# PSUM reuse ordering between setup and the group pipeline, and LayerNorm moments computed from the statistics records

A Trainium2 kernel in raw Bass, reviewed for correctness before it was run.

## The reference

~~~python
import numpy as np
import jax
import jax.numpy as jnp
def _softmax(x, axis=-1):
    return jax.nn.softmax(x, axis=axis)
def _gelu(x):
    return jax.nn.gelu(x, approximate=True)
def _silu(x):
    return jax.nn.silu(x)
def _sigmoid(x):
    return jax.nn.sigmoid(x)
def _layernorm(x, axis=-1, eps=1e-05):
    m = jnp.mean(x, axis=axis, keepdims=True)
    v = jnp.var(x, axis=axis, keepdims=True)
    return (x - m) / jnp.sqrt(v + eps)
def _scatter_add(tgt, idx, src, axis=0):
    return tgt.at[idx].add(src)
def _segment_sum(src, seg, n):
    return jax.ops.segment_sum(src, seg, n)
kernel_name = 'mk_seq_postln_d1_jaxref_r8_1ed4a5'
def setup_inputs(seed: int=0):
    np.random.seed(seed)
    _w = jnp.asarray
    def _L0_attn_setup():
        import jax, jax.numpy as jnp
        import numpy as np
        BATCH, SEQ, D_MODEL, STATE_DIM = (8, 256, 128, 128)
        def _cayley_circulant_eigenvalues(a_params, n):
            half_n = n // 2
            a_full = jnp.zeros((n,), dtype=a_params.dtype)
            a_full = a_full.at[1:half_n].set(a_params[:half_n - 1])
            a_full = a_full.at[half_n + 1:].set(-a_params[:half_n - 1][::-1])
            omega = jnp.fft.fft(a_full).imag
            w2 = omega * omega
            denom = 1.0 + w2
            return ((1.0 - w2) / denom + 1j * (-2.0 * omega / denom)).astype(jnp.complex64)
        key = jax.random.key(seed)
        k1, k2, k3, k4 = jax.random.split(key, 4)
        u = jax.random.normal(k1, (BATCH, SEQ, D_MODEL), dtype=jnp.float32)
        a_params = jax.random.normal(k2, (STATE_DIM // 2,), dtype=jnp.float32) * 0.1
        B_w = jax.random.normal(k3, (STATE_DIM, D_MODEL), dtype=jnp.float32) / np.sqrt(D_MODEL).astype(np.float32)
        C_w = jax.random.normal(k4, (D_MODEL, STATE_DIM), dtype=jnp.float32) / np.sqrt(STATE_DIM).astype(np.float32)
        D = jnp.zeros((D_MODEL,), dtype=jnp.float32)
        return {'u': u, 'a_params': a_params, 'B_w': B_w, 'C_w': C_w, 'D': D}
    _L0_attn_in = _L0_attn_setup()
    def _L0_ffn_setup():
        import jax, jax.numpy as jnp
        import numpy as np
        D = 128
        H = 256
        E = 8
        TOP_K = 2
        N_SHARED = 1
        B, S = (2, 128)
        key = jax.random.key(seed)
        ks = jax.random.split(key, 12)
        sc = 0.02
        return {'hidden': jax.random.normal(ks[0], (B, S, D), jnp.float32), 'router_w': jax.random.normal(ks[1], (D, E), jnp.float32) * sc, 'router_b': jnp.zeros((E,), jnp.float32), 'sw1': jax.random.normal(ks[2], (D, H), jnp.float32) * sc, 'sb1': jnp.zeros((H,), jnp.float32), 'sw2': jax.random.normal(ks[3], (H, D), jnp.float32) * sc, 'sb2': jnp.zeros((D,), jnp.float32), 'rw1': jax.random.normal(ks[4], (E, D, H), jnp.float32) * sc, 'rb1': jnp.zeros((E, H), jnp.float32), 'rw2': jax.random.normal(ks[5], (E, H, D), jnp.float32) * sc, 'rb2': jnp.zeros((E, D), jnp.float32)}
    _L0_ffn_in = _L0_ffn_setup()
    _d = {'L0_attn_u': _L0_attn_in['u'], 'L0_attn_a_params': _L0_attn_in['a_params'], 'L0_attn_B_w': _L0_attn_in['B_w'], 'L0_attn_C_w': _L0_attn_in['C_w'], 'L0_attn_D': _L0_attn_in['D'], 'L0_ffn_router_w': _L0_ffn_in['router_w'], 'L0_ffn_router_b': _L0_ffn_in['router_b'], 'L0_ffn_sw1': _L0_ffn_in['sw1'], 'L0_ffn_sb1': _L0_ffn_in['sb1'], 'L0_ffn_sw2': _L0_ffn_in['sw2'], 'L0_ffn_sb2': _L0_ffn_in['sb2'], 'L0_ffn_rw1': _L0_ffn_in['rw1'], 'L0_ffn_rb1': _L0_ffn_in['rb1'], 'L0_ffn_rw2': _L0_ffn_in['rw2'], 'L0_ffn_rb2': _L0_ffn_in['rb2']}
    _x0 = _d['L0_attn_u']
    _d['L0_attn_u'] = jax.random.normal(jax.random.fold_in(jax.random.key(seed), 1), (32, 256, 128), dtype=_x0.dtype)
    del _x0
    return _d
def reference(L0_attn_u, L0_attn_a_params, L0_attn_B_w, L0_attn_C_w, L0_attn_D, L0_ffn_router_w, L0_ffn_router_b, L0_ffn_sw1, L0_ffn_sb1, L0_ffn_sw2, L0_ffn_sb2, L0_ffn_rw1, L0_ffn_rb1, L0_ffn_rw2, L0_ffn_rb2):
    def _L0_attn_ref(u, a_params, B_w, C_w, D):
        import jax, jax.numpy as jnp
        import numpy as np
        BATCH, SEQ, D_MODEL, STATE_DIM = (8, 256, 128, 128)
        def _cayley_circulant_eigenvalues(a_params, n):
            half_n = n // 2
            a_full = jnp.zeros((n,), dtype=a_params.dtype)
            a_full = a_full.at[1:half_n].set(a_params[:half_n - 1])
            a_full = a_full.at[half_n + 1:].set(-a_params[:half_n - 1][::-1])
            omega = jnp.fft.fft(a_full).imag
            w2 = omega * omega
            denom = 1.0 + w2
            return ((1.0 - w2) / denom + 1j * (-2.0 * omega / denom)).astype(jnp.complex64)
        n = B_w.shape[0]
        lambdas = _cayley_circulant_eigenvalues(a_params, n)
        Bu = jnp.einsum('bsd,nd->bsn', u, B_w)
        def step(h, bu_t):
            Wh = jnp.fft.ifft(lambdas * jnp.fft.fft(h.astype(jnp.float32))).real.astype(h.dtype)
            h_new = Wh + bu_t
            return (h_new, h_new)
        h0 = jnp.zeros((u.shape[0], n), dtype=u.dtype)
        _, hs = jax.lax.scan(step, h0, jnp.swapaxes(Bu, 0, 1))
        y = jnp.einsum('sbn,dn->bsd', hs, C_w) + D * u
        return y
    def _L0_ffn_ref(hidden, router_w, router_b, sw1, sb1, sw2, sb2, rw1, rb1, rw2, rb2):
        import jax, jax.numpy as jnp
        import numpy as np
        D = 128
        H = 256
        E = 8
        TOP_K = 2
        N_SHARED = 1
        B, S = (2, 128)
        b, s, d = hidden.shape
        T = b * s
        flat = hidden.reshape(T, d)
        router_logits = flat @ router_w + router_b
        router_probs = jax.nn.softmax(router_logits, axis=-1)
        topk_probs, topk_idx = jax.lax.top_k(router_probs, TOP_K)
        weights = jnp.zeros_like(router_probs).at[jnp.arange(T)[:, None], topk_idx].add(topk_probs)
        sh = jax.nn.gelu(flat @ sw1 + sb1, approximate=False)
        shared_out = (sh @ sw2 + sb2) / N_SHARED
        h1 = jax.nn.gelu(jnp.einsum('td,edh->teh', flat, rw1) + rb1[None], approximate=False)
        expert_out = jnp.einsum('teh,ehd->ted', h1, rw2) + rb2[None]
        mixed = jnp.einsum('ted,te->td', expert_out, weights)
        return (shared_out + mixed).reshape(b, s, d)
    x = L0_attn_u
    x = _layernorm(x + _L0_attn_ref(x, L0_attn_a_params, L0_attn_B_w, L0_attn_C_w, L0_attn_D), axis=-1)
    x = _layernorm(x + _L0_ffn_ref(x, L0_ffn_router_w, L0_ffn_router_b, L0_ffn_sw1, L0_ffn_sb1, L0_ffn_sw2, L0_ffn_sb2, L0_ffn_rw1, L0_ffn_rb1, L0_ffn_rw2, L0_ffn_rb2), axis=-1)
    return x
_drawn_inputs = setup_inputs
def setup_inputs(seed=0):
    import zlib
    import numpy as np
    out = dict(_drawn_inputs(seed))
    spreads = {'L0_attn_D': (0.0, 0.601),
     'L0_ffn_router_b': (0.0, 0.627),
     'L0_ffn_sb1': (0.0, 0.513),
     'L0_ffn_sb2': (0.0, 0.1),
     'L0_ffn_rb1': (0.0, 0.8),
     'L0_ffn_rb2': (0.0, 0.342)}
    factors = {'L0_ffn_rw1': 6.529, 'L0_ffn_rw2': 5.848}
    for name, (base, spread) in spreads.items():
        noise = np.random.default_rng([zlib.crc32(name.encode()), seed]).standard_normal(out[name].shape)
        drawn = base * np.exp(spread * noise) if base else spread * noise
        out[name] = jnp.asarray(drawn.astype(out[name].dtype))
    for name, factor in factors.items():
        out[name] = (out[name] * factor).astype(out[name].dtype)
    return out
~~~

## The kernel before

This version failed with a data race:

~~~text
PsumBankConflict: PSUM bank conflict (core 0): PE WRITE(bank1) and the earlier DVE READ(bank1) both use PSUM bank 1, partitions 0-31, and nothing orders them: the earlier instruction is DVE instruction #3 and engine PE is only synchronized with DVE instructions through #0. Two engines may not access one 2048-byte PSUM bank within the same 32-partition quadrant at the same time, reads included and whether or not their bytes overlap (here partitions 0-127 on DVE and 0-127 on PE): the bank is one single-ported RAM per partition and the hardware does not arbitrate. On trn2 the NEFF runs to completion and NRT reports TRAINIUM_NC_ERROR_TYPE_PSUM_COLLISION (NRT_EXEC_COMPLETED_WITH_ERR, code 1004), a colliding read can return corrupted data and a colliding Activation or DVE write is mostly dropped; measured for every pairing of a PE write, an Activation read or write and a DVE read or write in one block, clean across quadrants and across banks. Order the two with a semaphore wait, or put them on different banks. (neuron-cc's scheduler fences such pairs, in a pass concourse does not run; Tile serializes the accesses to each PSUM bank.)
Prior Instruction I-2161 : DVE TensorCopy wait:S[set_pe]>=1 out=[dt.float32@lam_set+2:[[8, 128], [1, 1]]] in=[dt.float32@bank1_set:[[512, 128], [1, 1]]]  update:S[tab]++1
[cut]
~~~

~~~python
from contextlib import ExitStack
import numpy as np
import concourse.bass as bass
from concourse import mybir
F32 = mybir.dt.float32
F32R = mybir.dt.float32r
ALU = mybir.AluOpType
ACT = mybir.ActivationFunctionType
AX = mybir.AxisListType.X
P = 128
SEQ = 256
NSEQ = 32
GT = 512
NG = NSEQ * SEQ // GT
TPG = GT // P
SPG = GT // SEQ
E = 8
NX = E + 1
HB = 2
HID = HB * P
EPS = 1e-5
PEEL = 6
LAST = 14
def shape_constants():
    n = np.arange(P)
    p = np.arange(P)
    k = np.where(p <= 64, p, p - 64)
    im = p > 64
    edge = (p == 0) | (p == 64)
    ang = 2 * np.pi * np.outer(n, k) / P
    cos, sin = np.cos(ang), np.sin(ang)
    sin[:, edge] = 0
    to_basis = np.where(im, -sin, cos)
    to_turned = np.where(im, -cos, -sin)
    to_turned[:, edge] = 0
    m = np.where(edge, 1.0, 2.0)
    from_basis = np.where(im, -sin, cos) * m / P
    from_turned = np.where(im, -cos, -sin) * m / P
    from_turned[:, edge] = 0
    omega = np.zeros((P, P))
    omega[:63] = -2 * np.sin(2 * np.pi * np.outer(np.arange(1, 64), k) / P)
    omega[:, edge] = 0
    key = np.tile(E - np.arange(E), (P, 1))
    row01 = np.zeros((P, 2))
    row01[0, 0] = row01[1, 1] = 1
    parts = [to_basis, to_turned, from_basis, from_turned, np.eye(P), omega, key, row01]
    return np.ascontiguousarray(np.concatenate(parts, axis=1).astype(np.float32))
NCONST = 6 * P + E + 2
def build(nc, consts, u, a_params, B_w, C_w, D, router_w, router_b, sw1, sb1, sw2, sb2, rw1, rb1, rw2, rb2, out):
    x_d = u.rearrange("b s d -> (b s) d").rearrange("(g t p) d -> g p t d", p=P, t=TPG)
    out_d = out.rearrange("b s d -> (b s) d").rearrange("(g t p) d -> g p t d", p=P, t=TPG)
    with ExitStack() as ctx:
        def sb(name, shape, dt=F32):
            return ctx.enter_context(nc.sbuf_tensor(name, shape, dt))
        def sem(name):
            return ctx.enter_context(nc.semaphore(name))
        bank = [ctx.enter_context(nc.psum_tensor(f"bank{i}", [P, 512], F32)) for i in range(8)]
        ps_xT, ps_b1, ps_b2, ps_x1T, ps_lg = bank[0], bank[1], bank[2], bank[3], bank[4]
        ps_r = [bank[5], bank[6]]
        ps_h = bank[0:4]
        ps_y = bank[4:8]
        cst = sb("cst", [P, NCONST])
        to_basis, to_turned, from_basis, from_turned, ident, omega_m = (
            cst[:, i * P:(i + 1) * P] for i in range(6))
        first_key = cst[:, 6 * P:6 * P + E]
        row0, row1 = (cst[:, 6 * P + E + i:6 * P + E + i + 1] for i in range(2))
        bw = sb("bw", [P, P])
        cw = sb("cw", [P, P])
        cwT = sb("cwT", [P, P])
        apar = sb("apar", [64, 1])
        dcol = sb("dcol", [P, 1])
        rw = sb("rw", [P, E])
        rw_hi = sb("rw_hi", [P, E], F32R)
        rw_lo = sb("rw_lo", [P, E], F32R)
        rbias = sb("rbias", [P, E])
        g1T = sb("g1T", [P, P])
        g2T = sb("g2T", [P, P])
        m1T = sb("m1T", [P, P])
        m2T = sb("m2T", [P, P])
        skip = sb("skip", [P, P])
        lam = sb("lam", [P, 8])
        cosT = sb("cosT", [P, SEQ])
        sinT = sb("sinT", [P, SEQ])
        tmpT = sb("tmpT", [P, 2, SEQ // 2])
        w1f = sb("w1f", [P, NX, HID])
        w1_hi = sb("w1_hi", [P, NX, HID], F32R)
        w1_lo = sb("w1_lo", [P, NX, HID], F32R)
        w2 = sb("w2", [P, NX, HB, P])
        b1r = sb("b1r", [NX * HB, P])
        b1c = sb("b1c", [P, NX * HB])
        b2f = sb("b2f", [2, NX, P])
        b2h = sb("b2h", [2, NX, P])
        b2l = sb("b2l", [2, NX, P])
        b2 = sb("b2", [2, NX, P], F32R)
        ones2 = sb("ones2", [2, P], F32R)
        onesf = sb("onesf", [2, P])
        xg = [sb(f"xg{i}", [P, TPG, P]) for i in range(2)]
        uT = [sb(f"uT{i}", [P, GT]) for i in range(2)]
        z1 = sb("z1", [P, GT])
        z2 = sb("z2", [P, GT])
        run = sb("run", [P, GT])
        h = [sb(f"h{i}", [P, HB, GT]) for i in range(2)]
        hc = [h[i][:, 0, :] for i in range(2)]
        hs = [h[i][:, 1, :] for i in range(2)]
        st = sb("st", [P, TPG, 6])
        mv = sb("mv", [P, TPG, 2])
        veps = sb("veps", [P, TPG])
        lnv = sb("lnv", [P, TPG])
        rs0 = sb("rs0", [P, TPG])
        nt = sb("nt", [P, 4, TPG])
        rstd = sb("rstd", [P, TPG])
        lg = sb("lg", [P, TPG, E])
        lgs = sb("lgs", [P, TPG, E])
        ex = sb("ex", [P, TPG, E])
        pr = sb("pr", [P, TPG, E])
        pr2 = sb("pr2", [P, TPG, E])
        rt = sb("rt", [P, 4, TPG, E])
        rc = sb("rc", [P, 8, TPG])
        x1b = [sb(f"x1b{i}", [P, TPG, P]) for i in range(2)]
        xr_hi = [sb(f"xr_hi{i}", [P, GT], F32R) for i in range(2)]
        xr_lo = [sb(f"xr_lo{i}", [P, GT], F32R) for i in range(2)]
        X1 = sb("X1", [P, NG * TPG, P])
        x1_hi = sb("x1_hi", [P, NG * GT], F32R)
        x1_lo = sb("x1_lo", [P, NG * GT], F32R)
        wt = sb("wt", [P, NG * TPG, E])
        mv2 = sb("mv2", [P, NG * TPG, 2])
        veps2 = sb("veps2", [P, NG * TPG])
        lnv2 = sb("lnv2", [P, NG * TPG])
        rs02 = sb("rs02", [P, NG * TPG])
        nt2 = sb("nt2", [P, 3, NG * TPG])
        rstd2 = sb("rstd2", [P, NG * TPG])
        s_small = sem("s_small")
        s_wload = sem("s_wload")
        x_in = [sem(f"x_in{i}") for i in range(2)]
        x1_kept = [sem(f"x1_kept{i}") for i in range(2)]
        hi_kept = [sem(f"hi_kept{i}") for i in range(2)]
        lo_kept = [sem(f"lo_kept{i}") for i in range(2)]
        w_parts = sem("w_parts")
        set_pe = sem("set_pe")
        set_act = sem("set_act")
        set_dve = sem("set_dve")
        tab = sem("tab")
        xT_ps = sem("xT_ps")
        uT_sb = sem("uT_sb")
        b_ps = sem("b_ps")
        z_sb = sem("z_sb")
        run_sb = sem("run_sb")
        rot_sb = sem("rot_sb")
        r_ps = sem("r_ps")
        stats = sem("stats")
        aggr = sem("aggr")
        veps_sb = sem("veps_sb")
        lnv_sb = sem("lnv_sb")
        rs0_sb = sem("rs0_sb")
        newton = sem("newton")
        x1_sb = sem("x1_sb")
        x1T_ps = sem("x1T_ps")
        hi_sb = sem("hi_sb")
        lo_sb = sem("lo_sb")
        lg_ps = sem("lg_ps")
        lg_sb = sem("lg_sb")
        lgs_sb = sem("lgs_sb")
        lmax = sem("lmax")
        b2_step = sem("b2_step")
        ex_sb = sem("ex_sb")
        rchain = sem("rchain")
        wt_sb = sem("wt_sb")
        h_ps = sem("h_ps")
        h_sb = sem("h_sb")
        y_ps = sem("y_ps")
        acc_sb = sem("acc_sb")
        st2 = sem("st2")
        out_sb = sem("out_sb")
        out_done = sem("out_done")
        block = ctx.enter_context(nc.Block())
        def pipeline(eng, step):
            for i in range(-1, PEEL):
                step(i, i % 2)
            with eng.Fori(PEEL, LAST - 1, 2) as i:
                step(i, 0)
                step(i + 1, 1)
            for i in range(LAST, NG + 3):
                step(i, i % 2)
        def is_first(g):
            return isinstance(g, int) and g == 0
        def group(i, lag):
            g = i - lag
            return g if not isinstance(g, int) or 0 <= g < NG else None
        def reused(eng, s, g, depth, each=1):
            if not isinstance(g, int) or g >= depth:
                eng.wait_ge(s, (g - (depth - 1)) * each)
        def slot_count(g, v):
            return 8 * g + 16 - 8 * v
        def free_slot(eng, s, g, v):
            if not isinstance(g, int) or g >= 2:
                eng.wait_ge(s, slot_count(g - 2, v))
        def tile(a, n):
            return a[:, bass.ds(n, 1), :].rearrange("p o d -> p (o d)")
        @block.sync
        def _(sp):
            small = [(cst[:, :], consts), (bw[:, :], B_w), (cw[:, :], C_w),
                     (apar[:, :], a_params.rearrange("(p o) -> p o", o=1)),
                     (dcol[:, :], D.rearrange("(p o) -> p o", o=1)),
                     (rw[:, :], router_w), (rbias[:, :], router_b.partition_broadcast(P))]
            for dst, src in small:
                sp.dma_start(dst, src).then_inc(s_small, 16)
            for g in range(2):
                sp.dma_start(xg[g][:, :, :], x_d[g]).then_inc(x_in[g], 16)
            big = [(w1f[:, 0:E, :], rw1.rearrange("e d h -> d e h")), (w1f[:, E, :], sw1),
                   (b1r[0:E * HB, :], rb1.rearrange("e (b h) -> (e b) h", b=HB)),
                   (b1r[E * HB:, :], sb1.rearrange("(b h) -> b h", b=HB)),
                   (b2f[0:1, 0:E, :], rb2.unsqueeze(0)), (b2f[1:2, 0:E, :], rb2.unsqueeze(0)),
                   (b2f[0:1, E, :], sb2.unsqueeze(0)), (b2f[1:2, E, :], sb2.unsqueeze(0)),
                   (w2[:, E, :, :], sw2.rearrange("(b h) d -> h b d", b=HB))]
            for e in range(E):
                big.append((w2[:, e, :, :], rw2[e].rearrange("(b h) d -> h b d", b=HB)))
            for dst, src in big:
                sp.dma_start(dst, src).then_inc(s_wload, 16)
            def keep(g, v):
                sp.wait_ge(x1_sb, g + 1)
                sp.dma_start(X1[:, bass.ds(g * TPG, TPG), :], x1b[v][:, :, :]).then_inc(x1_kept[v], 16)
                sp.wait_ge(lo_sb, g + 1)
                sp.wait_ge(hi_sb, g + 1)
                sp.dma_start(x1_hi[:, bass.ds(g * GT, GT)].bitcast(F32), xr_hi[v][:, :].bitcast(F32)).then_inc(hi_kept[v], 16)
                sp.dma_start(x1_lo[:, bass.ds(g * GT, GT)].bitcast(F32), xr_lo[v][:, :].bitcast(F32)).then_inc(lo_kept[v], 16)
            with sp.Fori(0, NG - 3, 2) as g:
                for v in range(2):
                    sp.wait_ge(xT_ps, g + v + 1)
                    sp.dma_start(xg[v][:, :, :], x_d[bass.ds(g + v + 2, 1)].rearrange("o p t d -> (o p) t d")).then_inc(x_in[v], 16)
                    keep(g + v, v)
            for g in range(NG - 2, NG):
                keep(g, g % 2)
            with sp.Fori(0, NG) as g:
                sp.wait_ge(out_sb, g + 1)
                sp.dma_start(out_d[bass.ds(g, 1)].rearrange("o p t d -> (o p) t d"), X1[:, bass.ds(g * TPG, TPG), :]).then_inc(out_done, 16)
            sp.wait_ge(out_done, NG * 16)
        @block.tensor
        def _(pe):
            mm = pe.matmul
            pe.wait_ge(s_small, 7 * 16)
            mm(ps_b1[:, 0:1], omega_m[0:63, :], apar[0:63, :], start=True, stop=True).then_inc(set_pe, 1)
            mm(ps_b2[:, 0:P], bw[:, :], to_basis, start=True, stop=True)
            mm(ps_b2[:, P:2 * P], bw[:, :], to_turned, start=True, stop=True)
            pe.transpose(ps_b2[:, 2 * P:3 * P], cw[:, :], ident).then_inc(set_pe, 1)
            pe.wait_ge(set_act, 1)
            mm(ps_x1T[:, 0:P], from_basis, cwT[:, :], start=True, stop=True)
            mm(ps_x1T[:, P:2 * P], from_turned, cwT[:, :], start=True, stop=True).then_inc(set_pe, 1)
            pe.wait_ge(s_wload, 17 * 16)
            pe.transpose(ps_lg[:, 0:NX * HB], b1r[:, :], ident[0:NX * HB, 0:NX * HB]).then_inc(set_pe, 1)
            def step(i, v):
                g = group(i, 1)
                if g is not None:
                    w = 1 - v
                    pe.wait_ge(rot_sb, g + 1)
                    if is_first(g):
                        pe.wait_ge(set_act, 3)
                        pe.wait_ge(set_dve, 1)
                    reused(pe, x1_sb, g, 2)
                    for t in range(TPG):
                        c = slice(t * P, (t + 1) * P)
                        mm(ps_r[w][:, c], hc[w][:, c], m1T[:, :], start=True, stop=False)
                        mm(ps_r[w][:, c], hs[w][:, c], m2T[:, :], start=False, stop=False)
                        last = mm(ps_r[w][:, c], uT[w][:, c], skip[:, :], start=False, stop=True)
                    last.then_inc(r_ps, 1)
                g = group(i, 3)
                if g is not None:
                    pe.wait_ge(hi_sb, g + 1)
                    pe.wait_ge(lo_sb, g + 1)
                    if is_first(g):
                        pe.wait_ge(set_act, 4)
                        pe.wait_ge(w_parts, 2)
                    reused(pe, lg_sb, g, 1)
                    w = 1 - v
                    for t in range(TPG):
                        c = slice(t * P, (t + 1) * P)
                        o = ps_lg[:, t * E:(t + 1) * E]
                        mm(o, xr_hi[w][:, c], rw_hi[:, :], start=True, stop=False)
                        mm(o, xr_hi[w][:, c], rw_lo[:, :], start=False, stop=False)
                        last = mm(o, xr_lo[w][:, c], rw_hi[:, :], start=False, stop=True)
                    last.then_inc(lg_ps, 1)
                g = group(i, 0)
                if g is not None:
                    pe.wait_ge(uT_sb, g + 1)
                    if is_first(g):
                        pe.wait_ge(set_act, 2)
                    reused(pe, z_sb, g, 1)
                    mm(ps_b1[:, :], g1T[:, :], uT[v][:, :], start=True, stop=True)
                    mm(ps_b2[:, :], g2T[:, :], uT[v][:, :], start=True, stop=True).then_inc(b_ps, 1)
                g = group(i, 2)
                if g is not None:
                    pe.wait_ge(x1_sb, g + 1)
                    reused(pe, lo_sb, g, 1)
                    reused(pe, hi_sb, g, 1)
                    for t in range(TPG):
                        last = pe.transpose(ps_x1T[:, t * P:(t + 1) * P], x1b[v][:, t, :], ident)
                    last.then_inc(x1T_ps, 1)
                g = group(i, -1)
                if g is not None:
                    w = 1 - v
                    pe.wait_ge(x_in[w], slot_count(g, w))
                    reused(pe, uT_sb, g, 1)
                    for t in range(TPG):
                        last = pe.transpose(ps_xT[:, t * P:(t + 1) * P], xg[w][:, t, :], ident)
                    last.then_inc(xT_ps, 1)
            pipeline(pe, step)
            for s in (uT_sb, z_sb, x1_sb, hi_sb, lo_sb, lg_sb):
                pe.wait_ge(s, NG)
            for v in range(2):
                pe.wait_ge(hi_kept[v], NG * 8)
                pe.wait_ge(lo_kept[v], NG * 8)
            pe.wait_ge(w_parts, 7)
            def first_layer(g, n, k, e):
                if not isinstance(n, int) or n >= 2:
                    pe.wait_ge(h_sb, 2 * n - 2)
                xh, xl = (a[:, bass.ds(g * GT, GT)] for a in (x1_hi, x1_lo))
                for b in range(HB):
                    o = ps_h[2 * k + b][:, :]
                    c = slice(b * P, (b + 1) * P)
                    mm(o, w1_hi[:, e, c], xh, start=True, stop=False)
                    mm(o, w1_lo[:, e, c], xh, start=False, stop=False)
                    mm(o, w1_hi[:, e, c], xl, start=False, stop=True).then_inc(h_ps, 1)
            def second_layer(n, k, e):
                pe.wait_ge(h_sb, 2 * n + 2)
                if not isinstance(n, int) or n >= 2:
                    pe.wait_ge(acc_sb, n - 1)
                for t in range(TPG):
                    c = slice(t * P, (t + 1) * P)
                    o = ps_y[k][:, c]
                    mm(o, ones2[:, :], b2[:, e, :], start=True, stop=False)
                    for b in range(HB):
                        last = mm(o, h[k][:, b, c], w2[:, e, b, :], start=False, stop=b == HB - 1)
                last.then_inc(y_ps, 1)
            ORDER = [E] + list(range(E))
            first_layer(0, 0, 0, E)
            for m in range(1, 2 * NX):
                first_layer(m // NX, m, m % 2, ORDER[m % NX])
                second_layer(m - 1, (m - 1) % 2, ORDER[(m - 1) % NX])
            with pe.Fori(2, NG - 1, 2) as g:
                for m in range(2 * NX):
                    first_layer(g + m // NX, g * NX + m, m % 2, ORDER[m % NX])
                    second_layer(g * NX + (m - 1), (m - 1) % 2, ORDER[(m - 1) % NX])
            second_layer(NG * NX - 1, (NG * NX - 1) % 2, ORDER[-1])
        @block.gpsimd
        def _(pool):
            pool.wait_ge(s_small, 7 * 16)
            pool.tensor_copy(rw_hi[:, :], rw[:, :]).then_inc(w_parts, 1)
            pool.wait_ge(w_parts, 1)
            pool.tensor_tensor(rw_lo[:, :], rw[:, :], rw_hi[:, :].bitcast(F32), ALU.subtract).then_inc(w_parts, 1)
            pool.memset(onesf[:, :], 1.0).then_inc(w_parts, 1)
            pool.wait_ge(s_wload, 17 * 16)
            pool.tensor_copy(w1_hi[:, :, :], w1f[:, :, :]).then_inc(w_parts, 1)
            pool.wait_ge(w_parts, 4)
            pool.tensor_copy(ones2[:, :], onesf[:, :])
            pool.tensor_tensor(w1_lo[:, :, :], w1f[:, :, :], w1_hi[:, :, :].bitcast(F32), ALU.subtract).then_inc(w_parts, 1)
            pool.tensor_copy(b2h[:, :, :].bitcast(F32R), b2f[:, :, :]).then_inc(w_parts, 1)
            pool.wait_ge(w_parts, 6)
            pool.tensor_tensor(b2l[:, :, :], b2f[:, :, :], b2h[:, :, :], ALU.subtract).then_inc(b2_step, 1)
            pool.wait_ge(b2_step, 1)
            pool.tensor_scalar(b2l[:, :, :], b2l[:, :, :], row1[0:2, :], None, ALU.mult).then_inc(b2_step, 1)
            pool.tensor_scalar(b2h[:, :, :], b2h[:, :, :], row0[0:2, :], None, ALU.mult).then_inc(b2_step, 1)
            pool.wait_ge(b2_step, 3)
            pool.tensor_tensor(b2[:, :, :], b2h[:, :, :], b2l[:, :, :], ALU.add).then_inc(w_parts, 1)
        @block.scalar
        def _(act):
            act.wait_ge(set_pe, 2)
            act.copy(cwT[:, :], ps_b2[:, 2 * P:3 * P]).then_inc(set_act, 1)
            act.copy(g1T[:, :], ps_b2[:, 0:P])
            act.copy(g2T[:, :], ps_b2[:, P:2 * P]).then_inc(set_act, 1)
            act.wait_ge(set_pe, 3)
            act.copy(m1T[:, :], ps_x1T[:, 0:P])
            act.copy(m2T[:, :], ps_x1T[:, P:2 * P]).then_inc(set_act, 1)
            act.wait_ge(set_pe, 4)
            act.copy(b1c[:, :], ps_lg[:, 0:NX * HB]).then_inc(set_act, 1)
            def step(i, v):
                g = group(i, 1)
                if g is not None:
                    act.wait_ge(veps_sb, g + 1)
                    act.activation(lnv[:, :], veps[:, :], ACT.Ln).then_inc(lnv_sb, 1)
                    act.wait_ge(lnv_sb, g + 1)
                    reused(act, x1_sb, g, 1)
                    act.activation(rs0[:, :], lnv[:, :], ACT.Exp, scale=-0.5).then_inc(rs0_sb, 1)
                g = group(i, 3)
                if g is not None:
                    act.wait_ge(lgs_sb, g + 1)
                    reused(act, wt_sb, g, 1)
                    act.activation(ex[:, :, :], lgs[:, :, :], ACT.Exp).then_inc(ex_sb, 1)
                g = group(i, 2)
                if g is not None:
                    act.wait_ge(x1T_ps, g + 1)
                    reused(act, lg_ps, g, 2)
                    free_slot(act, hi_kept[v], g, v)
                    act.copy(xr_hi[v][:, :], ps_x1T[:, :]).then_inc(hi_sb, 1)
                g = group(i, -1)
                if g is not None:
                    act.wait_ge(xT_ps, g + 1)
                    reused(act, r_ps, g, 2)
                    act.copy(uT[1 - v][:, :], ps_xT[:, :]).then_inc(uT_sb, 1)
            pipeline(act, step)
            act.wait_ge(r_ps, NG)
            def hidden(n, k, e):
                if not isinstance(n, int) or n >= 2:
                    act.wait_ge(y_ps, n - 1)
                for b in range(HB):
                    act.wait_ge(h_ps, 2 * n + b + 1)
                    act.activation(h[k][:, b, :], ps_h[2 * k + b][:, :], ACT.Gelu,
                                   bias=b1c[:, e * HB + b:e * HB + b + 1]).then_inc(h_sb, 1)
            ORDER = [E] + list(range(E))
            for m in range(2 * NX):
                hidden(m, m % 2, ORDER[m % NX])
            with act.Fori(2, NG - 1, 2) as g:
                for m in range(2 * NX):
                    hidden(g * NX + m, m % 2, ORDER[m % NX])
            act.wait_ge(st2, 1)
            act.activation(lnv2[:, :], veps2[:, :], ACT.Ln).then_inc(lnv_sb, 1)
            act.wait_ge(lnv_sb, NG + 1)
            act.activation(rs02[:, :], lnv2[:, :], ACT.Exp, scale=-0.5).then_inc(rs0_sb, 1)
        @block.vector
        def _(dve):
            def linker(s):
                n = [0]
                def link(base, ins):
                    n[0] += 1
                    ins.then_inc(s, 1)
                    dve.wait_ge(s, base + n[0])
                return link, n
            link, _ = linker(tab)
            dve.wait_ge(s_small, 7 * 16)
            link(0, dve.tensor_scalar(lam[:, 7:8], dcol[:, :], 1.0, None, ALU.add))
            dve.tensor_scalar(skip[:, :], ident, lam[:, 7:8], None, ALU.mult).then_inc(set_dve, 1)
            dve.wait_ge(set_pe, 1)
            link(0, dve.tensor_copy(lam[:, 2:3], ps_b1[:, 0:1]))
            link(0, dve.tensor_tensor(lam[:, 3:4], lam[:, 2:3], lam[:, 2:3], ALU.mult))
            link(0, dve.tensor_scalar(lam[:, 4:5], lam[:, 3:4], 1.0, None, ALU.add))
            link(0, dve.reciprocal(lam[:, 5:6], lam[:, 4:5]))
            link(0, dve.tensor_scalar(lam[:, 6:7], lam[:, 3:4], -1.0, 1.0, ALU.mult, ALU.add))
            link(0, dve.tensor_tensor(lam[:, 0:1], lam[:, 6:7], lam[:, 5:6], ALU.mult))
            link(0, dve.tensor_scalar(lam[:, 6:7], lam[:, 2:3], -2.0, None, ALU.mult))
            link(0, dve.tensor_tensor(lam[:, 1:2], lam[:, 6:7], lam[:, 5:6], ALU.mult))
            dve.memset(cosT[:, 0:1], 1.0)
            link(0, dve.memset(sinT[:, 0:1], 0.0))
            n = 1
            while n < SEQ:
                c, s = lam[:, 0:1], lam[:, 1:2]
                dve.tensor_scalar(tmpT[:, 0, 0:n], sinT[:, 0:n], s, None, ALU.mult)
                link(0, dve.tensor_scalar(tmpT[:, 1, 0:n], cosT[:, 0:n], s, None, ALU.mult))
                dve.scalar_tensor_tensor(out=cosT[:, n:2 * n], in0=cosT[:, 0:n], scalar=c, in1=tmpT[:, 0, 0:n],
                                         op0=ALU.mult, op1=ALU.subtract)
                link(0, dve.scalar_tensor_tensor(out=sinT[:, n:2 * n], in0=sinT[:, 0:n], scalar=c,
                                                 in1=tmpT[:, 1, 0:n], op0=ALU.mult, op1=ALU.add))
                dve.tensor_tensor(lam[:, 2:3], s, s, ALU.mult)
                link(0, dve.tensor_tensor(lam[:, 3:4], c, s, ALU.mult))
                link(0, dve.scalar_tensor_tensor(out=lam[:, 0:1], in0=c, scalar=c, in1=lam[:, 2:3],
                                                 op0=ALU.mult, op1=ALU.subtract))
                link(0, dve.tensor_scalar(lam[:, 1:2], lam[:, 3:4], 2.0, None, ALU.mult))
                n *= 2
            cos2 = cosT[:, :].unsqueeze(1).to_broadcast([P, SPG, SEQ])
            sin2 = sinT[:, :].unsqueeze(1).to_broadcast([P, SPG, SEQ])
            per_e = [P, TPG, E]
            NEWTON, ROUTE = 4, 15
            T = dve.tensor_tensor
            def seqs(a):
                return a.rearrange("p (s t) -> p s t", s=SPG)
            def refine(link, base, v, y0, t, y):
                link(base, T(t[0], y0, y0, ALU.mult))
                link(base, T(t[1], v, t[0], ALU.mult))
                link(base, dve.tensor_scalar(t[2], t[1], -0.5, 1.5, ALU.mult, ALU.add))
                link(base, T(y, t[2], y0, ALU.mult))
            def step(i, v):
                g = group(i, 1)
                if g is not None:
                    w = 1 - v
                    dve.wait_ge(r_ps, g + 1)
                    for t in range(TPG):
                        last = dve.bn_stats(st[:, t, :], ps_r[w][:, t * P:(t + 1) * P])
                    last.then_inc(stats, 1)
                    dve.wait_ge(stats, g + 1)
                    for t in range(TPG):
                        last = dve.bn_aggr(mv[:, t, :], st[:, t, :])
                    last.then_inc(aggr, 1)
                    dve.wait_ge(aggr, g + 1)
                    dve.tensor_scalar(veps[:, :], mv[:, :, 1], EPS, None, ALU.add).then_inc(veps_sb, 1)
                g = group(i, 3)
                if g is not None:
                    dve.wait_ge(lg_ps, g + 1)
                    T(lg[:, :, :], ps_lg[:, 0:TPG * E].rearrange("p (t e) -> p t e", e=E),
                      rbias[:, :].unsqueeze(1).to_broadcast(per_e), ALU.add).then_inc(lg_sb, 1)
                    dve.wait_ge(lg_sb, g + 1)
                    dve.reduce_max(rc[:, 0, :], lg[:, :, :], AX).then_inc(lmax, 1)
                    dve.wait_ge(lmax, g + 1)
                    T(lgs[:, :, :], lg[:, :, :], rc[:, 0, :].unsqueeze(2).to_broadcast(per_e),
                      ALU.subtract).then_inc(lgs_sb, 1)
                g = group(i, 0)
                if g is not None:
                    dve.wait_ge(b_ps, g + 1)
                    T(seqs(z1[:, :]), seqs(ps_b1[:, :]), cos2, ALU.mult)
                    T(seqs(z2[:, :]), seqs(ps_b2[:, :]), sin2, ALU.mult).then_inc(z_sb, 1)
                    dve.wait_ge(z_sb, g + 1)
                    for q in range(SPG):
                        c = slice(q * SEQ, (q + 1) * SEQ)
                        last = dve.tensor_tensor_scan(run[:, c], z1[:, c], z2[:, c], 0.0, op0=ALU.add, op1=ALU.add)
                    last.then_inc(run_sb, 1)
                    dve.wait_ge(run_sb, g + 1)
                    reused(dve, r_ps, g, 2)
                    T(seqs(hc[v]), seqs(run[:, :]), cos2, ALU.mult)
                    T(seqs(hs[v]), seqs(run[:, :]), sin2, ALU.mult).then_inc(rot_sb, 1)
                g = group(i, 2)
                if g is not None:
                    dve.wait_ge(x1T_ps, g + 1)
                    dve.wait_ge(hi_sb, g + 1)
                    reused(dve, lg_ps, g, 2)
                    free_slot(dve, lo_kept[v], g, v)
                    T(xr_lo[v][:, :], ps_x1T[:, :], xr_hi[v][:, :].bitcast(F32), ALU.subtract).then_inc(lo_sb, 1)
                g = group(i, 1)
                if g is not None:
                    w = 1 - v
                    dve.wait_ge(rs0_sb, g + 1)
                    link, n = linker(newton)
                    refine(link, g * NEWTON, veps[:, :], rs0[:, :], [nt[:, k, :] for k in range(3)], rstd[:, :])
                    assert n[0] == NEWTON
                    reused(dve, x1T_ps, g, 2)
                    free_slot(dve, x1_kept[w], g, w)
                    for t in range(TPG):
                        last = dve.tensor_scalar(x1b[w][:, t, :], ps_r[w][:, t * P:(t + 1) * P], mv[:, t, 0:1],
                                                 rstd[:, t:t + 1], ALU.subtract, ALU.mult)
                    last.then_inc(x1_sb, 1)
                g = group(i, 3)
                if g is not None:
                    dve.wait_ge(ex_sb, g + 1)
                    link, n = linker(rchain)
                    base = g * ROUTE
                    def over_e(a):
                        return a.unsqueeze(2).to_broadcast(per_e)
                    keys = first_key.unsqueeze(1).to_broadcast(per_e)
                    link(base, dve.reduce_sum(rc[:, 1, :], ex[:, :, :], AX))
                    link(base, dve.reciprocal(rc[:, 2, :], rc[:, 1, :]))
                    link(base, T(pr[:, :, :], ex[:, :, :], over_e(rc[:, 2, :]), ALU.mult))
                    def largest(p, top, best, mask):
                        link(base, dve.reduce_max(top, p, AX))
                        link(base, T(rt[:, 2, :, :], p, over_e(top), ALU.is_equal))
                        link(base, T(rt[:, 3, :, :], rt[:, 2, :, :], keys, ALU.mult))
                        link(base, dve.reduce_max(best, rt[:, 3, :, :], AX))
                        link(base, T(mask, rt[:, 3, :, :], over_e(best), ALU.is_equal))
                    largest(pr[:, :, :], rc[:, 3, :], rc[:, 4, :], rt[:, 0, :, :])
                    link(base, dve.scalar_tensor_tensor(out=pr2[:, :, :], in0=rt[:, 0, :, :], scalar=-2.0, in1=pr[:, :, :],
                                                        op0=ALU.mult, op1=ALU.add))
                    largest(pr2[:, :, :], rc[:, 5, :], rc[:, 6, :], rt[:, 1, :, :])
                    link(base, T(rt[:, 2, :, :], rt[:, 0, :, :], rt[:, 1, :, :], ALU.add))
                    assert n[0] == ROUTE
                    T(wt[:, bass.ds(g * TPG, TPG), :], pr[:, :, :], rt[:, 2, :, :], ALU.mult).then_inc(wt_sb, 1)
            pipeline(dve, step)
            for v in range(2):
                dve.wait_ge(x1_kept[v], NG * 8)
            dve.wait_ge(wt_sb, NG)
            def add(g, n, k, e):
                dve.wait_ge(y_ps, n + 1)
                if not isinstance(n, int) or n >= 1:
                    dve.wait_ge(acc_sb, n)
                if e == E:
                    x = X1[:, bass.ds(g * TPG, TPG), :].rearrange("p t d -> p (t d)")
                    T(x, ps_y[k][:, :], x, ALU.add).then_inc(acc_sb, 1)
                    return
                for t in range(TPG):
                    x = tile(X1, g * TPG + t)
                    last = dve.scalar_tensor_tensor(out=x, in0=ps_y[k][:, t * P:(t + 1) * P],
                                                    scalar=wt[:, bass.ds(g * TPG + t, 1), e],
                                                    in1=x, op0=ALU.mult, op1=ALU.add)
                last.then_inc(acc_sb, 1)
            ORDER = [E] + list(range(E))
            for m in range(2 * NX):
                add(m // NX, m, m % 2, ORDER[m % NX])
            with dve.Fori(2, NG - 1, 2) as g:
                for m in range(2 * NX):
                    add(g + m // NX, g * NX + m, m % 2, ORDER[m % NX])
            dve.wait_ge(acc_sb, NG * NX)
            with dve.Fori(0, NG) as g:
                for t in range(TPG):
                    last = dve.bn_stats(st[:, t, :], tile(X1, g * TPG + t))
                last.then_inc(stats, 1)
                dve.wait_ge(stats, g + (NG + 1))
                for t in range(TPG):
                    last = dve.bn_aggr(mv2[:, bass.ds(g * TPG + t, 1), :].rearrange("p o d -> p (o d)"), st[:, t, :])
                last.then_inc(aggr, 1)
            dve.wait_ge(aggr, 2 * NG)
            dve.tensor_scalar(veps2[:, :], mv2[:, :, 1], EPS, None, ALU.add).then_inc(st2, 1)
            dve.wait_ge(rs0_sb, NG + 1)
            link, n = linker(newton)
            refine(link, NG * NEWTON, veps2[:, :], rs02[:, :], [nt2[:, k, :] for k in range(3)], rstd2[:, :])
            with dve.Fori(0, NG) as g:
                for t in range(TPG):
                    x = tile(X1, g * TPG + t)
                    last = dve.tensor_scalar(x, x, mv2[:, bass.ds(g * TPG + t, 1), 0],
                                             rstd2[:, bass.ds(g * TPG + t, 1)], ALU.subtract, ALU.mult)
                last.then_inc(out_sb, 1)
_INS = ['L0_attn_u', 'L0_attn_a_params', 'L0_attn_B_w', 'L0_attn_C_w', 'L0_attn_D', 'L0_ffn_router_w', 'L0_ffn_router_b',
        'L0_ffn_sw1', 'L0_ffn_sb1', 'L0_ffn_sw2', 'L0_ffn_sb2', 'L0_ffn_rw1', 'L0_ffn_rb1', 'L0_ffn_rw2', 'L0_ffn_rb2']
_OUTS = [((NSEQ, SEQ, P), 'float32')]
def kernel(**inputs):
    import numpy as _np
    import concourse.bacc as _bacc
    from concourse import mybir as _mybir
    from concourse.bass_utils import run_bass_kernel_spmd as _run
    nc = _bacc.Bacc("TRN2", target_bir_lowering=False, num_devices=1)
    arrays, args = {}, []
    for name, a in [("consts", shape_constants())] + [(n, inputs[n]) for n in _INS]:
        a = _np.ascontiguousarray(a)
        arrays[f"in_{name}_dram"] = a
        args.append(nc.dram_tensor(f"in_{name}_dram", a.shape, _mybir.dt.from_np(a.dtype), kind="ExternalInput").ap())
    for i, (shape, dtype) in enumerate(_OUTS):
        dt = _mybir.dt.from_np(_np.dtype(dtype))
        args.append(nc.dram_tensor(f"out_{i}_dram", shape, dt, kind="ExternalOutput").ap())
    build(nc, *args)
    r = _run(nc, [arrays], core_ids=[0])
    got = tuple(r.results[0][f"out_{i}_dram"] for i in range(len(_OUTS)))
    return got[0]
~~~

## The change

The change orders the tensor engine's first pipeline writes into the PSUM banks that setup borrowed, with a wait on the vector engine's table semaphore `tab` and one on `set_act`. It also replaces `bn_aggr` by a helper, `moments`, that combines the even and odd halves of each `bn_stats` record into a mean and a variance plus epsilon. The helper handles all four tiles of a group at once in the pipeline. In the last LayerNorm it handles all 64 tiles at once, so that loop only collects statistics into `sta2`.

~~~diff
--- before.py
+++ after.py
@@ -102,9 +102,10 @@
         h = [sb(f"h{i}", [P, HB, GT]) for i in range(2)]
         hc = [h[i][:, 0, :] for i in range(2)]
         hs = [h[i][:, 1, :] for i in range(2)]
         st = sb("st", [P, TPG, 6])
-        mv = sb("mv", [P, TPG, 2])
+        mt = sb("mt", [P, 3, TPG])
+        mean = sb("mean", [P, TPG])
         veps = sb("veps", [P, TPG])
         lnv = sb("lnv", [P, TPG])
         rs0 = sb("rs0", [P, TPG])
         nt = sb("nt", [P, 4, TPG])
@@ -122,9 +123,10 @@
         X1 = sb("X1", [P, NG * TPG, P])
         x1_hi = sb("x1_hi", [P, NG * GT], F32R)
         x1_lo = sb("x1_lo", [P, NG * GT], F32R)
         wt = sb("wt", [P, NG * TPG, E])
-        mv2 = sb("mv2", [P, NG * TPG, 2])
+        sta2 = sb("sta2", [P, NG * TPG, 6])
+        mean2 = sb("mean2", [P, NG * TPG])
         veps2 = sb("veps2", [P, NG * TPG])
         lnv2 = sb("lnv2", [P, NG * TPG])
         rs02 = sb("rs02", [P, NG * TPG])
         nt2 = sb("nt2", [P, 3, NG * TPG])
@@ -282,14 +284,17 @@
                 if g is not None:
                     pe.wait_ge(uT_sb, g + 1)
                     if is_first(g):
                         pe.wait_ge(set_act, 2)
+                        pe.wait_ge(tab, 2)
                     reused(pe, z_sb, g, 1)
                     mm(ps_b1[:, :], g1T[:, :], uT[v][:, :], start=True, stop=True)
                     mm(ps_b2[:, :], g2T[:, :], uT[v][:, :], start=True, stop=True).then_inc(b_ps, 1)
                 g = group(i, 2)
                 if g is not None:
                     pe.wait_ge(x1_sb, g + 1)
+                    if is_first(g):
+                        pe.wait_ge(set_act, 3)
                     reused(pe, lo_sb, g, 1)
                     reused(pe, hi_sb, g, 1)
                     for t in range(TPG):
                         last = pe.transpose(ps_x1T[:, t * P:(t + 1) * P], x1b[v][:, t, :], ident)
@@ -459,8 +464,20 @@
             NEWTON, ROUTE = 4, 15
             T = dve.tensor_tensor
             def seqs(a):
                 return a.rearrange("p (s t) -> p s t", s=SPG)
+            def moments(g, st, m, mean, veps):
+                me, mo, qe, qo = st[:, :, 1], st[:, :, 4], st[:, :, 2], st[:, :, 5]
+                T(m[:, 0, :], me, mo, ALU.add)
+                T(m[:, 1, :], me, mo, ALU.subtract)
+                T(m[:, 2, :], qe, qo, ALU.add).then_inc(aggr, 1)
+                dve.wait_ge(aggr, 2 * g + 1)
+                dve.tensor_scalar(mean[:, :], m[:, 0, :], 0.5, None, ALU.mult)
+                dve.tensor_scalar(m[:, 2, :], m[:, 2, :], 1.0 / P, EPS, ALU.mult, ALU.add)
+                dve.scalar_tensor_tensor(out=m[:, 1, :], in0=m[:, 1, :], scalar=0.25, in1=m[:, 1, :],
+                                         op0=ALU.mult, op1=ALU.mult).then_inc(aggr, 1)
+                dve.wait_ge(aggr, 2 * g + 2)
+                return T(veps[:, :], m[:, 1, :], m[:, 2, :], ALU.add)
             def refine(link, base, v, y0, t, y):
                 link(base, T(t[0], y0, y0, ALU.mult))
                 link(base, T(t[1], v, t[0], ALU.mult))
                 link(base, dve.tensor_scalar(t[2], t[1], -0.5, 1.5, ALU.mult, ALU.add))
@@ -473,13 +490,9 @@
                     for t in range(TPG):
                         last = dve.bn_stats(st[:, t, :], ps_r[w][:, t * P:(t + 1) * P])
                     last.then_inc(stats, 1)
                     dve.wait_ge(stats, g + 1)
-                    for t in range(TPG):
-                        last = dve.bn_aggr(mv[:, t, :], st[:, t, :])
-                    last.then_inc(aggr, 1)
-                    dve.wait_ge(aggr, g + 1)
-                    dve.tensor_scalar(veps[:, :], mv[:, :, 1], EPS, None, ALU.add).then_inc(veps_sb, 1)
+                    moments(g, st, mt, mean, veps).then_inc(veps_sb, 1)
                 g = group(i, 3)
                 if g is not None:
                     dve.wait_ge(lg_ps, g + 1)
                     T(lg[:, :, :], ps_lg[:, 0:TPG * E].rearrange("p (t e) -> p t e", e=E),
@@ -519,9 +532,9 @@
                     assert n[0] == NEWTON
                     reused(dve, x1T_ps, g, 2)
                     free_slot(dve, x1_kept[w], g, w)
                     for t in range(TPG):
-                        last = dve.tensor_scalar(x1b[w][:, t, :], ps_r[w][:, t * P:(t + 1) * P], mv[:, t, 0:1],
+                        last = dve.tensor_scalar(x1b[w][:, t, :], ps_r[w][:, t * P:(t + 1) * P], mean[:, t:t + 1],
                                                  rstd[:, t:t + 1], ALU.subtract, ALU.mult)
                     last.then_inc(x1_sb, 1)
                 g = group(i, 3)
                 if g is not None:
@@ -573,23 +586,19 @@
                     add(g + m // NX, g * NX + m, m % 2, ORDER[m % NX])
             dve.wait_ge(acc_sb, NG * NX)
             with dve.Fori(0, NG) as g:
                 for t in range(TPG):
-                    last = dve.bn_stats(st[:, t, :], tile(X1, g * TPG + t))
+                    last = dve.bn_stats(tile(sta2, g * TPG + t), tile(X1, g * TPG + t))
                 last.then_inc(stats, 1)
-                dve.wait_ge(stats, g + (NG + 1))
-                for t in range(TPG):
-                    last = dve.bn_aggr(mv2[:, bass.ds(g * TPG + t, 1), :].rearrange("p o d -> p (o d)"), st[:, t, :])
-                last.then_inc(aggr, 1)
-            dve.wait_ge(aggr, 2 * NG)
-            dve.tensor_scalar(veps2[:, :], mv2[:, :, 1], EPS, None, ALU.add).then_inc(st2, 1)
+            dve.wait_ge(stats, 2 * NG)
+            moments(NG, sta2, nt2, mean2, veps2).then_inc(st2, 1)
             dve.wait_ge(rs0_sb, NG + 1)
             link, n = linker(newton)
             refine(link, NG * NEWTON, veps2[:, :], rs02[:, :], [nt2[:, k, :] for k in range(3)], rstd2[:, :])
             with dve.Fori(0, NG) as g:
                 for t in range(TPG):
                     x = tile(X1, g * TPG + t)
-                    last = dve.tensor_scalar(x, x, mv2[:, bass.ds(g * TPG + t, 1), 0],
+                    last = dve.tensor_scalar(x, x, mean2[:, bass.ds(g * TPG + t, 1)],
                                              rstd2[:, bass.ds(g * TPG + t, 1)], ALU.subtract, ALU.mult)
                 last.then_inc(out_sb, 1)
 _INS = ['L0_attn_u', 'L0_attn_a_params', 'L0_attn_B_w', 'L0_attn_C_w', 'L0_attn_D', 'L0_ffn_router_w', 'L0_ffn_router_b',
         'L0_ffn_sw1', 'L0_ffn_sb1', 'L0_ffn_sw2', 'L0_ffn_sb2', 'L0_ffn_rw1', 'L0_ffn_rb1', 'L0_ffn_rw2', 'L0_ffn_rb2']
~~~

## The check

The check is the build for the chip, then a run in the instruction-level simulator with its race detector on. The run must end, and the outputs must be finite and agree with the reference within bounds. The ways it can end:

A. it passes
B. a data race: two accesses to the same memory (SBUF, PSUM or DRAM) that nothing orders, a PSUM bank conflict among them
C. a semaphore race: a wait that different increments can meet, or an increment or clear that is not ordered with a wait and can change what the wait sees
D. deadlock or hang: instructions wait on each other for ever, whether the build finds the cycle, the simulator stops, or the run times out
E. NaN or inf turns up in an output or on the way
F. wrong values: finite, but they differ from the reference by more than the check allows
G. a read of memory that was never written or still holds another tile's data, or an access out of bounds
H. the build refuses the kernel: no space, an operand or instruction that the hardware rules do not allow, or a check of the builder such as low-precision accumulation
I. the chip stops the program with an error

## The review, before the run

The earlier run stopped at the first pipeline write of bank 1, so everything after it needs tracing as well as the diff.

**Bank 1.** Setup writes `ps_b1[:, 0:1]`, and DVE copies it into `lam[:, 2:3]`. That copy is the second `link` on `tab`; the first is the `lam[:, 7:8]` add. Only DVE increments `tab`, in order, so `pe.wait_ge(tab, 2)` covers the only setup read of the bank. DVE reaches that copy after `s_small` and `set_pe` 1, both already past on PE, so no cycle arises.

**Other borrowed banks.**
- Bank 2: the ACT copies end at `set_act` 2, which PE waits for at group 0.
- Bank 3: they end at `set_act` 3, waited for at lag 1 and again before the transposes.
- Bank 4: the `b1c` copy is `set_act` 4, waited for before the first logits.

**Banks in steady state.**
- Bank 0 is guarded by `uT_sb`, banks 1 and 2 by `z_sb`, and bank 4 by `lg_sb`.
- Bank 3 is guarded by `hi_sb` and `lo_sb`. DVE waits `hi_sb` before its own read, so ACT and DVE do not meet there.
- Banks 5 and 6 use `x1_sb` at depth 2.
- Before the FFN, PE waits for all six semaphores at `NG`, so `ps_h` and `ps_y` start on drained banks.

**`aggr` counts.** There are two increments per call. Group g waits for 2g+1 and then 2g+2. After 16 groups the value is 32, and the final call waits for 33 and 34.

**`stats` counts.** The pipeline makes 16 increments and the final loop 16 more; the wait is `2 * NG` = 32. `st2`, `lnv_sb`, `rs0_sb` and `newton` keep their old totals.

**Hazards inside `moments`.** The first three writes precede the first wait. The in-place updates of `m[:, 1, :]` and `m[:, 2, :]` and the write of `mean` precede the second wait, and `veps` is formed after it. The next group's overwrites follow DVE's own `stats` wait, so earlier reads have finished. `nt2` serves as scratch and is reused by `refine` only after `rs0_sb`, which depends on `st2`.

**Formula.** With 64 even and 64 odd elements, the mean is (me+mo)/2. The variance is (M2e+M2o)/128 + 0.25(me−mo)². The code computes exactly this if a record is count, mean, count×variance per half. That layout is the least trusted place: nothing in the code proves it, and an error there would give finite wrong values.

**Buffers.**
- `uT` and `hc`/`hs` wait on `r_ps`.
- `x1b` waits on `x1T_ps` and `x1_kept`.
- `xr_hi` and `xr_lo` wait on `lg_ps` and their kept semaphores.
- `slot_count` gives 16, 32, … for each parity, and each slot's DMA is issued after the previous one on that semaphore has completed.

**Deadlock.** PE's step i needs only ACT and DVE results from steps up to i−1. Its final load wait needs SP to pass `keep(i-2)`, which depends on the transposes PE issues earlier in the same step.

**FFN.** First-layer reuse waits `h_sb` 2n−2, second-layer reuse waits `acc_sb` n−1, and ACT waits `y_ps` n−1. Each names the use two trips back.

**Build.** SBUF use by my sum rises from about 206.4 kB to 207.7 kB per partition, against about 213 kB usable by the Trainium skill's SBUF page. No `mv` or `mv2` reference remains. The instruction forms used by `moments` already appear elsewhere. `bn_stats` writing to a register offset is new, but `bn_aggr` did the same.

**Numerics.** The rotation algebra, λ=1 at the edge bins and the doubling tables check out. Residual risk lies in near-tied expert choices and the rounding of the hi/lo split, both untouched here.

A 0.80, B 0.06, C 0.02, D 0.02, E 0.01, F 0.05, G 0.01, H 0.03, I 0.00

Forecast: A.

## The result

The version passed the check.

## Why

**Bank 1 is the place the earlier run decides.** That run stopped on "PE WRITE(bank1) and the earlier DVE READ(bank1)". The DVE instruction is the TensorCopy into `lam` that waits on `set_pe` and updates `tab`. In code order it is the third DVE instruction, after the `lam[:, 7:8]` add and the `skip` multiply, and its increment is the second on `tab`, because `skip` increments `set_dve`. In the old code, PE's path to `mm(ps_b1[:, :], g1T[:, :], uT[v][:, :], ...)` for group 0 waited on DMA semaphores and, among those of the compute engines, only on `uT_sb` and `set_act`, both raised by ACT. The new `pe.wait_ge(tab, 2)` names the copy itself. Nothing but DVE increments `tab`, so no other engine can meet the wait, and the conflict is gone in the run that passed.

A wait for 1 would have been met by the `lam[:, 7:8]` add, before the copy, and would have left the same pair unordered (not run). A wait placed before the `omega_m` matmul would have hung: the copy waits on that matmul's `set_pe` increment (not run).

**The second new wait adds nothing that PE lacked.** Group 0 reaches lag 1 in step 1, where PE already waits `set_act` 3, and reaches lag 2 in step 2. PE works in order, so the transposes into bank 3 were already behind ACT's copies of `m1T` and `m2T`. A run without it is not shown.

**`aggr` moved from one increment per group to two.** The waits moved with it: `2 * g + 1` and `2 * g + 2`. Sixteen groups bring it to 32, and the last call waits for 33 and 34. Had the old `g + 1` stayed, group 1 would have waited for 2, which group 0 had already reached, and the in-place updates of `m` would have lost their order (not run).

**Scratch and records.**
- `m[:, 1, :]` and `m[:, 2, :]` are updated after the first wait and read for `veps` after the second.
- In the final LayerNorm each `bn_stats` writes its own place in `sta2`. Dropping the wait inside the loop is therefore safe, and `dve.wait_ge(stats, 2 * NG)` covers 16 + 16 increments. With the four-tile `st` kept, each trip would have overwritten the one before.
- `nt2` is scratch for `moments` and then for `refine`. Between the two stands `dve.wait_ge(rs0_sb, NG + 1)`. ACT raises that only after `act.wait_ge(st2, 1)`, and the last instruction of `moments` raises `st2`.

**Values.** The code takes fields 1 and 4 as means and fields 2 and 5 as sums of squared deviations, each over 64 elements. The variance is then the sum of fields 2 and 5 divided by 128, plus a quarter of the squared difference of the means. Had those fields held plain variances, that first term would have been 64 times too small and the outputs plainly wrong. The pass supports the reading, in the simulator and within the check's bounds. No term subtracts two large squares.

**What the evidence does not settle.** The ordering and the moments changed together. The earlier run stopped before its values could be compared, and its message is cut. Whether `bn_aggr` would have passed with the `tab` wait alone is not run, nor is the new arithmetic on its own.

## On a chip

The pass does not settle whether near-tied expert choices and the Gelu results stay within bounds on a chip: the Trainium skill's page "ScalarE: Activation LUTs" gives a measured error of up to 165 ULP for `exp`, and nothing shown tells how closely the simulator follows the tables or the F32R products. The field layout of `bn_stats` on the chip likewise rests on the simulator run alone.

## The review in hindsight

The forecast was right. The deciding step was to count the increments on `tab` rather than accept that a wait had been added: "the second `link` on `tab`; the first is the `lam[:, 7:8]` add". It then followed every other bank borrowed in setup, which matters because a detector's first report can hide a second one.

The recount of `aggr` with real numbers (32, then 33 and 34) closed the likeliest new race. Naming the record layout as the least trusted place was fair, since no line of the kernel proves it; only the run did.

One small omission: it lists the `set_act` 3 wait as met "at lag 1 and again before the transposes" without saying that the second wait is redundant. Its paragraph on bank 1 does name `pe.wait_ge(tab, 2)` as the wait that covers the reported read.

## What to carry to other kernels

When setup borrows a PSUM bank that a pipeline later writes, list each setup access, read or write, by engine and check that the first pipeline write is ordered after every one from another engine; here the ACT readers were covered and the single DVE reader was not. Count which increment of the semaphore belongs to that reader, since a value one too low can be met by an earlier instruction. When a helper changes how often it increments a semaphore, recompute every wait on it, including those after the loop.
